# A change to a kernel

A Trainium2 kernel in raw Bass. Each change is traced through the code before it is run; then its result is given, and at the end why.

## The inputs

From the reference program:

~~~python
kernel_name = 'mk_flamingo_gated_d1_seqx_r2_5986d2'
~~~

The reference program's inputs, by name, type and shape:

~~~text
x: float32 [4, 1024, 512]
ctx_1024: float32 [4, 1024, 512]
mask_BxS2_bk0: bool [4, 1024]
g_xattn: float32 [1]
g_ffn: float32 [1]
L0_xattn_rms_scale: float32 [512]
L0_xattn_q_w: float32 [4, 512, 128]
L0_xattn_kv_w: float32 [2, 1, 512, 128]
L0_xattn_out_w: float32 [4, 128, 512]
L0_ffn_router_w: float32 [8, 512]
L0_ffn_lora_down: float32 [8, 16, 512]
L0_ffn_lora_up: float32 [8, 512, 16]
~~~

## The kernel

This version passes the check below. Parts that the changes do not touch are left out, as marked.

~~~python
from contextlib import ExitStack
import numpy as np
import concourse.bass as bass
from concourse import mybir
F32 = mybir.dt.float32
F32R = mybir.dt.float32r
U8 = mybir.dt.uint8
I32 = mybir.dt.int32
ALU = mybir.AluOpType
ACT = mybir.ActivationFunctionType
AX = mybir.AxisListType
P = 128
B, S, D = 4, 1024, 512
NH, HD = 4, 128
E, R, TOPK = 8, 16, 2
ER = E * R
KC = D // P
CH = 512
NC = S // CH
T = CH // P
GK = 256
NG = S // GK
# ... lines 23 to 39 left out
def gated_block(nc, x, ctx_in, mask, g_xattn, g_ffn, rms_scale, q_w, kv_w, out_w, router_w,
                lora_down, lora_up, q_table, k_table, out):
    stack = ExitStack()
    with stack:
        def sb(name, shape, dt=F32):
            return stack.enter_context(nc.sbuf_tensor(name, shape, dt))
        def sem(name):
            return stack.enter_context(nc.semaphore(name))
        wq = [sb(f"wq_{p}", [P, KC, NH * HD], F32R) for p in "hl"]
        wkv = [sb(f"wkv_{p}", [P, 2, KC, HD], F32R) for p in "hl"]
# ... lines 50 to 53 left out
        qtab = sb("qtab", [P, 2, S])
        ktab = sb("ktab", [P, 2, CH])
# ... lines 56 to 65 left out
        qT = [sb(f"qT_{p}", [P, NH, CH], F32R) for p in "hl"]
        kT = [sb(f"kT_{p}", [P, S], F32R) for p in "hl"]
        v = [sb(f"v_{p}", [P, S // P, HD], F32R) for p in "hl"]
        q_swap = sb("q_swap", [P, CH])
        q_sin = sb("q_sin", [P, CH])
        q_rot = sb("q_rot", [P, CH])
# ... lines 72 to 76 left out
        bias = sb("bias", [P, S])
# ... lines 78 to 88 left out
        lsum = sb("lsum", [P, NH * T])
        lrec = sb("lrec", [P, NH * T])
# ... lines 91 to 97 stand in the diff
        tp = [stack.enter_context(nc.psum_tensor(f"tp{i}", [P, 512], F32)) for i in range(2)]
        enc = stack.enter_context(nc.psum_tensor("enc", [P, 512], F32))
        tbank, qbank = bank[0:2], bank[2]
# ... lines 101 to 103 left out
        raw_dn = x2[:, 2, :]
        raw_up = x2[:, 3, :].rearrange("p (k n) -> p k n", k=KC)
# ... lines 106 to 116 stand in the diff
            x_in0a x_in0b x_in1a x_in1b ln1_bn ln1_stats ln1_scales xn_ready tx_full tx_hi tx_done ty_full ty_hi ty_done
            q_full q_swapped q_sin_ok q_cos_ok q_sum q_hi q_done
            lg_full lg_min ex_done rec_done nrm_done tp_full tp_hi tp_done pv_full pv_hi pv_done
            op_full res_done ln2_bn ln2_stats ln2_var ln2_scales y_ready aff_ready up_full fin_done stored
            rt_full rt_read rt_neg gate_step compared rank_step rank_ok rt_exp gate_ok dn_full dn_hi dn_done
            ctx_in_s ktab_in mask_b_in bias_ok ctx_bn ctx_stats ctx_rms ctx_inv ctx_normed tc_full tc_hi tc_done
# ... lines 123 to 129 stand in the diff
            return proj, q_swap[:, :], q_sin[:, :], q_rot[:, :]
        def hold(eng, name, value):
            eng.wait_ge(s[name], value)
            eng.sem_inc(s["passed"], 1)
        def load_path(eng, b):
            return eng.value_load(flags[0:1, bass.ds(2 * b, 1)], min_val=0, max_val=1)
        def load_group(eng, b):
            return eng.value_load(flags[0:1, bass.ds(2 * b + 1, 1)], min_val=0, max_val=NG - 1)
# ... lines 138 to 142 left out
        class SHORT:
            nk = GK // P
            unit = 4
            blocks = 1
            bt = GK // P
            ahead = True
        class LONG:
            nk = S // P
            unit = 1
            blocks = 2
# ... lines 153 to 173 left out
        def _(sp):
# ... lines 175 to 180 left out
            def load_x(b, cc, half):
                tiles = slice(half * T // 2, (half + 1) * T // 2)
                sp.dma_start(xb[cc][:, tiles, :], rows(x_rows, b, cc, half * T // 2, T // 2)).then_inc(x_in[cc][half], 16)
            def load_ctx(b, long_path, group):
                def body(path):
# ... lines 186 to 190 left out
                    for k in range(path.blocks):
                        first = group * GK if path is SHORT else k * n
                        if k:
                            sp.wait_ge(s["tc_full"], b * 8 + 4)
                            sp.wait_ge(s["k_sum"], b * 2 + 1)
                        sp.dma_start(ctx_raw[:, 0:path.bt, :],
                                     ctx_in[bass.ds(b, 1), bass.ds(first, n), :]
# ... lines 198 to 204 stand in the diff
            sp.dma_start(raw_rms, rms_scale.rearrange("(k p) -> k p", p=P)).then_inc(s["raw_aux_in"], 16)
            sp.dma_start(raw_q.rearrange("p h k n -> p (h k) n"),
                         q_w.rearrange("h (k p) n -> p (h k) n", p=P)).then_inc(s["raw_w"], 16)
# ... lines 208 to 214 stand in the diff
            sp.dma_start(raw_dn, lora_down.rearrange("e r d -> (e r) d")).then_inc(s["raw_dn_in"], 16)
            for k in range(KC):
                sp.dma_start(raw_up[:, k, :].rearrange("p (e r) -> p e r", e=E),
                             lora_up[:, k * P:(k + 1) * P, :].rearrange("e p r -> p e r")).then_inc(s["raw_up_in"], 16)
            sp.wait_ge(s["tx_full"], T)
            sp.dma_start(raw_o, out_w.rearrange("h p n -> p h n")).then_inc(s["raw_w"], 16)
            def store(c):
                sp.wait_ge(s["fin_done"], (c + 1) * T + T)
                sp.dma_start(out_rows.rearrange("(c p) d -> p c d", p=P)[:, bass.ds(c * T, T), :], x2[:, :, :])\
                    .then_inc(s["stored"], 16)
            def step(b, cc, first=False, last=False):
                c = b * NC + cc
                if not (first or last):
                    for half in (0, 1):
                        sp.wait_ge(s["res_done"], (c - 1) * T + (half + 1) * T // 2)
# ... lines 230 to 247 left out
            sp.wait_ge(s["stored"], 16 * B * NC)
        @block.gpsimd
        def _(pool):
# ... lines 251 to 267 left out
            pool.drain().then_inc(s["const_ok"], 1)
            def ln1(c, half):
                two = slice(half * T // 2, (half + 1) * T // 2)
                at = c * 6 + half * 3
                hold(pool, "ln1_stats", c * T + (half + 1) * T // 2)
                pool.tensor_scalar(var1[:, two], mv1[:, two, 1], 1.0 + RMS_EPS, LN_EPS * RMS_EPS, ALU.mult, ALU.add)\
                    .then_inc(s["ln1_scales"], 1)
                pool.tensor_scalar(nm1[:, two], mv1[:, two, 0], -1.0, 0.0, ALU.mult, ALU.add).then_inc(s["ln1_scales"], 1)
                pool.wait_ge(s["ln1_scales"], at + 2)
                pool.tensor_tensor(rs1[:, two], var1[:, two], neg_half[:, two], ALU.pow).then_inc(s["ln1_scales"], 1)
            def xn(c, cc, half, reuse):
                hold(pool, "ln1_scales", c * 6 + half * 3 + 3)
                for t in range(half * T // 2, (half + 1) * T // 2):
                    if reuse:
                        hold(pool, "ty_full", (c - 2) * T + t + 1)
                    pool.tensor_scalar(norm[:, t, :], xb[cc][:, t, :], nm1[:, t:t + 1], rs1[:, t:t + 1],
                                       ALU.add, ALU.mult).then_inc(s["xn_ready"], 1)
# ... lines 285 to 292 left out
            def ctx_norm(b, path, k):
                w = 2 // path.blocks
                t0 = k * path.bt
                at = b * 6 + k * 3
                m, var = mvc[:, t0:t0 + path.bt, 0], mvc[:, t0:t0 + path.bt, 1]
                square, total, inv = (smallc[:, t0:t0 + path.bt, i] for i in range(3))
                pool.wait_ge(s["ctx_stats"], b * 8 + (t0 + path.bt) * path.unit)
                pool.tensor_tensor(square, m, m, ALU.mult).then_inc(s["ctx_rms"], w)
                pool.wait_ge(s["ctx_rms"], at + w)
                pool.tensor_tensor(total, square, var, ALU.add).then_inc(s["ctx_rms"], w)
                hold(pool, "ctx_rms", at + 2 * w)
                pool.tensor_scalar(total, total, RMS_EPS, 1.0, ALU.add, ALU.mult).then_inc(s["ctx_rms"], w)
                pool.wait_ge(s["ctx_rms"], at + 3 * w)
                pool.tensor_tensor(inv, total, neg_half[:, 0:path.bt], ALU.pow).then_inc(s["ctx_inv"], w)
                hold(pool, "ctx_inv", b * 2 + (k + 1) * w)
                for j in range(path.bt):
                    pool.tensor_scalar(ctx_raw[:, j, :], ctx_raw[:, j, :], smallc[:, t0 + j, 2:3], 1.0,
                                       ALU.mult, ALU.mult).then_inc(s["ctx_normed"], path.unit)
            def k_sines(b, path, k):
                n = path.bt * P
                w = 2 // path.blocks
                pool.wait_ge(s["k_swapped"], b * 4 + (k + 1) * w * 2)
                pool.wait_ge(s["ktab_in"], 16 * (b * 2 + (k + 1) * w))
                pool.tensor_tensor(q_sin[:, 0:n], q_swap[:, 0:n], ktab[:, 1, 0:n], ALU.mult).then_inc(s["k_sin"], w)
            def router_rank(b):
                n = [0]
                def link(ins):
                    n[0] += 1
                    ins.then_inc(s["rank_step"], 1)
                    pool.wait_ge(s["rank_step"], b * 4 + n[0])
                pool.wait_ge(s["compared"], 2 * (b + 1))
                link(pool.tensor_tensor(cmp[:, 2], cmp[:, 1], lower[:, :, :], ALU.mult))
                link(pool.tensor_tensor(cmp[:, 1], cmp[:, 0], cmp[:, 2], ALU.add))
                link(pool.tensor_tensor(cmp[:, 0, :, 0:4], cmp[:, 1, :, 0:4], cmp[:, 1, :, 4:8], ALU.add))
# ... lines 327 to 336 stand in the diff
                at = (c * T + t) * 3
                hold(pool, "ln2_stats", c * T + t + 1)
                pool.tensor_scalar(m[:, 0:1], mv2[:, t, 1:2], LN_EPS, 1.0, ALU.add, ALU.mult).then_inc(s["ln2_var"], 1)
# ... lines 340 to 342 left out
                pool.tensor_scalar(m[:, 2:3], mv2[:, t, 0:1], -1.0, m[:, 1:2], ALU.mult, ALU.mult).then_inc(s["ln2_var"], 1)
                pool.tensor_scalar(m[:, 3:4], m[:, 1:2], t12[:, 1:2], 1.0, ALU.mult, ALU.add).then_inc(s["ln2_scales"], 1)
                hold(pool, "ln2_var", at + 3)
                pool.tensor_scalar(m[:, 4:5], m[:, 2:3], t12[:, 1:2], 1.0, ALU.mult, ALU.mult).then_inc(s["ln2_scales"], 1)
            def affine(c, t):
                hold(pool, "y_ready", c * T + t + 1)
                pool.tensor_scalar(x2[:, t, :], x2[:, t, :], small2[:, t, 3:4], small2[:, t, 4:5],
# ... lines 350 to 367 stand in the diff
                    pool.wait_ge(s["wo_ok"], NH)
                if path.ahead:
                    normalize(path, c, 1)
                if not last:
                    ln1(c + 1, 0)
# ... lines 373 to 375 left out
                if not last:
                    ln1(c + 1, 1)
                    xn(c + 1, 1 - cc, 1, not first)
                if not path.ahead:
# ... lines 380 to 387 stand in the diff
                    q_sine(c + 1, 1 - cc, 0)
                if not path.ahead:
                    normalize(path, c, 3)
                if not last:
                    q_sine(c + 1, 1 - cc, 1)
            def outputs(path, b, cc, new_keys, first, last):
                c, ncc = b * NC + cc, 1 - cc
                if not last:
                    q_sine(c + 1, ncc, 2)
# ... lines 397 to 401 left out
                if new_keys:
                    k_sines(b + 1, path, 0)
                    if path.blocks == 2:
                        ctx_norm(b + 1, path, 1)
                        k_sines(b + 1, path, 1)
                if new_keys or last:
                    ln2(c, 1)
                if not last:
                    normalize(path, c + 1, 0)
                    if not new_keys:
# ... lines 412 to 423 stand in the diff
            act.activation(t12[:, :], gates_in[:, :], ACT.Tanh).then_inc(s["tanh_ok"], 1)
            def hi(dst, src, wait, at, done, inc=1):
                act.wait_ge(s[wait], at)
                act.activation(dst, src, ACT.Copy).then_inc(s[done], inc)
            def tx_hi(n, tiles=range(T)):
                for t in tiles:
                    hi(xT[0][:, :, t * P:(t + 1) * P], tbank[t % 2][:, :].rearrange("p (k n) -> p k n", k=KC),
                       "tx_full", n * T + t + 1, "tx_hi")
            def ty_hi(c, tiles=range(T)):
                for t in tiles:
                    hi(xT[0][:, :, t * P:(t + 1) * P], tbank[t % 2][:, :].rearrange("p (k n) -> p k n", k=KC),
# ... lines 435 to 446 stand in the diff
                for qt in range(T):
# ... lines 448 to 450 left out
                    act.activation(p, p, ACT.Exp, bias=lmin[:, i:i + 1], scale=-1.0,
                                   accum_out=lsum[:, i:i + 1]).then_inc(s["ex_done"], 1)
            def tp_high(path, c, h, kt):
                slot = (h % 2) * 2 + kt if path.ahead else kt % 4
                hi(pT[0][:, slot, :], tp[kt % 2][:, :], "tp_full", (c * NH + h) * 8 + (kt + 1) * path.unit, "tp_hi", path.unit)
            def pv_high(c, h):
                hi(eT[0][:, h, :], enc[:, :], "pv_full", c * NH + h + 1, "pv_hi")
            def y(c, t):
                act.wait_ge(s["ln2_scales"], (c * T + t) * 2 + 2)
                act.activation(norm[:, t, :], x2[:, t, :], ACT.Identity, bias=small2[:, t, 2:3],
                               scale=small2[:, t, 1:2]).then_inc(s["y_ready"], 1)
            def ctx_high(b, path, k):
                for j in range(path.bt):
                    kt = k * path.bt + j
                    hi(ctx_part(0, path)[:, :, j * P:(j + 1) * P], tbank[kt % 2][:, :].rearrange("p (k n) -> p k n", k=KC),
                       "tc_full", b * 8 + (kt + 1) * path.unit, "tc_hi", path.unit)
            def k_swap_halves(b, path, k):
# ... lines 468 to 475 stand in the diff
                at = b * 2 + (k + 1) * w
                act.wait_ge(s["k_sum"], at)
                act.activation(kT[0][:, k * n:(k + 1) * n], q_rot[:, 0:n], ACT.Copy).then_inc(s["k_hi"], w)
            def v_high(b, path, k):
                w = 2 // path.blocks
                n = path.bt * P
                hi(v[0][:, k * path.bt:(k + 1) * path.bt, :], enc[:, 0:n].rearrange("p (t n) -> p t n", n=HD),
                   "v_full", b * 2 + (k + 1) * w, "v_hi", w)
            def prologue():
                act.wait_ge(s["rms_ok"], 1)
                act.wait_ge(s["raw_w"], 16)
# ... lines 487 to 508 stand in the diff
                for h in range(NH):
                    act.activation(wo[0][:, h, :], raw_o[:, h, :], ACT.Copy, scale=t12[:, 0:1]).then_inc(s["wo_hi"], 1)
            def router_exp(b):
                act.wait_ge(s["rt_neg"], b + 1)
                act.activation(rt[:, 3, :], rt[:, 0, :], ACT.Exp, bias=rt[:, 2, 0:1]).then_inc(s["rt_exp"], 1)
            def down_high(c):
                act.wait_ge(s["dn_full"], c + 1)
                act.activation(dT[0][:, :], qbank[:, :], ACT.Copy, scale=gate[:, 0:1]).then_inc(s["dn_hi"], 1)
            def attention(path, b, cc, first, last):
# ... lines 518 to 529 left out
                def turned(h):
                    if path.ahead:
# ... lines 532 to 537 stand in the diff
                    y(c - 1, T - 2)
# ... lines 539 to 565 left out
            def outputs(path, b, cc, new_keys, first, last):
# ... lines 567 to 578 left out
                if new_keys:
# ... lines 580 to 582 left out
                    if path.blocks == 2:
# ... lines 584 to 586 left out
                        v_high(b + 1, path, 1)
# ... lines 588 to 597 stand in the diff
            down_high(B * NC - 1)
        @block.vector
        def _(dve):
            dve.sem_inc(s["fin_done"], T)
            def lo(dst, src, high, wait, at, done, inc=1):
                dve.wait_ge(s[wait], at)
                dve.tensor_tensor(dst, src, high.bitcast(F32), ALU.subtract).then_inc(s[done], inc)
            def ln1(b, cc, half):
                c = b * NC + cc
                tiles = range(half * T // 2, (half + 1) * T // 2)
                dve.wait_ge(s[f"x_in{cc}{'ab'[half]}"], b * 16 + 16)
                for t in tiles:
                    dve.bn_stats(st6[:, 0, t, :], xb[cc][:, t, :]).then_inc(s["ln1_bn"], 1)
                for t in tiles:
                    hold(dve, "ln1_bn", c * T + t + 1)
                    dve.bn_aggr(mv1[:, t, :], st6[:, 0, t, :]).then_inc(s["ln1_stats"], 1)
            def tx_lo(n, tiles=range(T)):
                for t in tiles:
                    lo(xT[1][:, :, t * P:(t + 1) * P], tbank[t % 2][:, :].rearrange("p (k n) -> p k n", k=KC),
                       xT[0][:, :, t * P:(t + 1) * P], "tx_hi", n * T + t + 1, "tx_done")
            def ty_lo(c, tiles=range(T)):
                for t in tiles:
                    lo(xT[1][:, :, t * P:(t + 1) * P], tbank[t % 2][:, :].rearrange("p (k n) -> p k n", k=KC),
# ... lines 621 to 644 stand in the diff
                o = (h % 2) * 1024 if path.ahead else 0
                for qt in range(T):
                    i = h * T + qt
                    src = lg[:, qt * w:(qt + 1) * w] if path.ahead else lg[:, :]
                    hold(dve, "lg_full", c * 16 + (i | 1 if path.ahead else i) + 1)
                    dve.tensor_tensor_reduce(probs[:, o + qt * w:o + (qt + 1) * w], src, bias[:, 0:w], 1.0, 3.4e38,
                                             ALU.add, ALU.min, lmin[:, i:i + 1]).then_inc(s["lg_min"], 1)
# ... lines 652 to 671 left out
            def ctx_stats(b, path, k):
                w = 2 // path.blocks
                dve.wait_ge(s["ctx_in_s"], 16 * (b * 2 + (k + 1) * w))
                for j in range(path.bt):
                    kt = k * path.bt + j
                    dve.bn_stats(st6[:, 2, j, :], ctx_raw[:, j, :]).then_inc(s["ctx_bn"], path.unit)
                    hold(dve, "ctx_bn", b * 8 + (kt + 1) * path.unit)
                    dve.bn_aggr(mvc[:, kt, :], st6[:, 2, j, :]).then_inc(s["ctx_stats"], path.unit)
            def mask_bias(b, path):
                m = path.nk * P
                dve.wait_ge(s["mask_b_in"], (b + 1) * 16)
                dve.tensor_scalar(bias[:, 0:m], mask_u8[:, 0:m], -FILL, FILL, ALU.mult, ALU.add)\
                    .then_inc(s["bias_ok"], 1)
            def ctx_low(b, path, k):
                for j in range(path.bt):
                    kt = k * path.bt + j
                    lo(ctx_part(1, path)[:, :, j * P:(j + 1) * P], tbank[kt % 2][:, :].rearrange("p (k n) -> p k n", k=KC),
                       ctx_part(0, path)[:, :, j * P:(j + 1) * P], "tc_hi", b * 8 + (kt + 1) * path.unit, "tc_done", path.unit)
            def k_cos(b, path, k, rotations):
                w = 2 // path.blocks
                n = path.bt * P
                at = b * 2 + (k + 1) * w
                if k:
                    dve.wait_ge(s["k_done"], at - w)
# ... lines 696 to 702 stand in the diff
                at = b * 2 + (k + 1) * w
                dve.wait_ge(s["k_cos"], at)
                dve.wait_ge(s["k_sin"], at)
                dve.tensor_tensor(q_rot[:, 0:n], q_rot[:, 0:n], q_sin[:, 0:n], ALU.add).then_inc(s["k_sum"], w)
                dve.wait_ge(s["k_hi"], at)
                dve.tensor_tensor(kT[1][:, k * n:(k + 1) * n], q_rot[:, 0:n],
                                  kT[0][:, k * n:(k + 1) * n].bitcast(F32), ALU.subtract).then_inc(s["k_done"], w)
            def v_low(b, path, k):
                w = 2 // path.blocks
# ... lines 712 to 715 left out
            def router_max(b):
                l = rt[:, 0, :]
                dve.wait_ge(s["rt_full"], b + 1)
                dve.tensor_copy(l, qbank[:, 0:E]).then_inc(s["rt_read"], 1)
# ... lines 720 to 726 left out
                dve.tensor_scalar(rt[:, 2, 0:1], rt[:, 1, 0:1], -1.0, None, ALU.mult).then_inc(s["rt_neg"], 1)
            def router_gate(b):
                dve.wait_ge(s["rank_ok"], b + 1)
                dve.wait_ge(s["rt_exp"], b + 1)
                dve.scalar_tensor_tensor(out=rt[:, 6, :], in0=rt[:, 4, :], scalar=TOPK - 0.5, in1=rt[:, 3, :],
                                         op0=ALU.is_lt, op1=ALU.mult).then_inc(s["gate_step"], 1)
                hold(dve, "gate_step", b * STEPS + 2)
                dve.tensor_reduce(rt[:, 7, 0:1], rt[:, 6, :], AX.X, ALU.add).then_inc(s["gate_step"], 1)
                dve.tensor_tensor(rt[:, 8, :], rt[:, 6, :], own[:, :], ALU.mult).then_inc(s["gate_step"], 1)
                hold(dve, "gate_step", b * STEPS + 4)
                dve.tensor_reduce(rt[:, 7, 1:2], rt[:, 8, :], AX.X, ALU.add).then_inc(s["gate_step"], 1)
                dve.reciprocal(rt[:, 7, 2:3], rt[:, 7, 0:1]).then_inc(s["gate_step"], 1)
                hold(dve, "gate_step", b * STEPS + 6)
                dve.scalar_tensor_tensor(out=gate[:, 0:1], in0=rt[:, 7, 1:2], scalar=rt[:, 7, 2:3],
                                         in1=t12[:, 1:2], op0=ALU.mult, op1=ALU.mult).then_inc(s["gate_ok"], 1)
            def down_low(gates, c):
                dve.wait_ge(s["gate_ok"], gates)
                dve.wait_ge(s["dn_hi"], c + 1)
                dve.scalar_tensor_tensor(out=dT[1][:, :], in0=qbank[:, :], scalar=gate[:, 0:1], in1=dT[0][:, :].bitcast(F32),
                                         op0=ALU.mult, op1=ALU.subtract).then_inc(s["dn_done"], 1)
            def final(c, t):
                dve.wait_ge(s["up_full"], c * T + t + 1)
                dve.wait_ge(s["aff_ready"], c * T + t + 1)
                dve.tensor_tensor(x2[:, t, :], tbank[t % 2][:, :], x2[:, t, :], ALU.add)\
                    .then_inc(s["fin_done"], 1)
            def split_scaled(raw, dst, high, scale, wait, at, done):
                dve.wait_ge(s[wait], at)
# ... lines 754 to 782 stand in the diff
                    .then_inc(s["rt_ok"], 1)
                dve.wait_ge(s["rms_ok"], 1)
                for k in range(KC):
                    split_scaled(raw_q[:, :, k, :], wq[1][:, k, :].rearrange("p (h n) -> p h n", h=NH),
                                 wq[0][:, k, :].rearrange("p (h n) -> p h n", h=NH), rms1[:, k:k + 1], "wq_hi", k + 1, "wq_ok")
                tx_lo(0)
# ... lines 789 to 810 stand in the diff
                    split_scaled(raw_o[:, h, :], wo[1][:, h, :], wo[0][:, h, :], t12[:, 0:1], "wo_hi", h + 1, "wo_ok")
            def attention(path, b, cc, first, last):
                c = b * NC + cc
                n = c + 1
                ncc = 1 - cc
# ... lines 816 to 847 left out
                if not last:
                    ln1(b + cc, ncc, 1)
                weighted(0)
                minima_ahead(2)
                turned(1)
# ... lines 853 to 862 stand in the diff
                minima_ahead(3)
# ... lines 864 to 868 left out
                if not last:
                    q_cos(n, ncc, 0)
# ... lines 871 to 890 left out
            def outputs(path, b, cc, new_keys, first, last):
# ... lines 892 to 899 left out
                if new_keys:
                    mask_bias(b + 1, path)
                residual_stats(0)
                if not last:
                    q_sum(n, 2)
                    if not new_keys:
                        q_low(n, 2)
                    q_cos(n, 1 - cc, 3)
                if new_keys:
                    ctx_low(b + 1, path, 0)
# ... lines 910 to 915 stand in the diff
                    k_cos(b + 1, path, 0, (n + 1) * NH)
                    k_low(b + 1, path, 0)
                    v_low(b + 1, path, 0)
                    if path.blocks == 2:
                        ctx_stats(b + 1, path, 1)
                        ctx_low(b + 1, path, 1)
                        k_cos(b + 1, path, 1, (n + 1) * NH)
                        k_low(b + 1, path, 1)
                        v_low(b + 1, path, 1)
# ... lines 925 to 932 stand in the diff
                if not new_keys:
# ... lines 934 to 938 left out
            ty_lo(B * NC - 1)
            down_low(B, B * NC - 1)
# ... lines 941 to 943 left out
        def _(pe):
            def product(dst, a, b, steps):
                last = None
                for i in range(steps):
                    for j, (p, q) in enumerate(((0, 0), (0, 1), (1, 0))):
                        last = pe.matmul(dst, a(p, i), b(q, i), start=(i == 0 and j == 0),
                                         stop=(i == steps - 1 and j == 2), skip_group_check=True)
                return last
# ... lines 952 to 977 left out
            def down(c, batch=None):
# ... lines 979 to 981 left out
                product(qbank[:, :], lambda p, k: wdn[p][:, k, :], lambda q, k: xT[q][:, k, :], KC)\
                    .then_inc(s["dn_full"], 1)
            def up(c, tiles=range(T)):
                for t in tiles:
# ... lines 986 to 989 left out
                    product(tbank[t % 2][:, :], lambda p, _: dT[p][:, t * P:(t + 1) * P],
# ... lines 991 to 1008 stand in the diff
                pe.wait_ge(s["q_done"], c * NH + h + 1)
                for qt in range(T):
                    i = c * 16 + h * T + qt
                    if h or qt:
                        if path.ahead and h and qt % 2 == 0:
                            pe.wait_ge(s["lg_min"], i - T + 2)
                        elif not path.ahead:
# ... lines 1016 to 1022 left out
            def turn_probs(path, c, h, kt, first):
# ... lines 1024 to 1028 left out
                elif not path.ahead and kt >= 2:
                    pe.wait_ge(s["tp_done"], at + kt - 1)
                elif not path.ahead and h:
# ... lines 1032 to 1037 stand in the diff
                last.then_inc(s["tp_full"], path.unit)
            def weigh_values(path, c, h, kt):
                slot = (h % 2) * 2 + kt if path.ahead else kt % 4
                pe.wait_ge(s["tp_done"], (c * NH + h) * 8 + (kt + 1) * path.unit)
                if kt == 0:
                    if not (isinstance(c, int) and c * NH + h == 0):
# ... lines 1044 to 1098 left out
            def turn_ctx(b, path, k):
                for j in range(path.bt):
# ... lines 1101 to 1104 left out
                    for kk in range(KC):
                        last = turn(tbank[kt % 2][:, kk * P:(kk + 1) * P], ctx_raw[:, j, kk * P:(kk + 1) * P])
                    last.then_inc(s["tc_full"], path.unit)
            def k_proj(b, path, k, rotations):
                w = 2 // path.blocks
                n = path.bt * P
# ... lines 1111 to 1119 stand in the diff
                if k:
                    pe.wait_ge(s["v_done"], b * 2 + k)
                for j in range(path.bt):
                    last = product(enc[:, j * P:(j + 1) * P], lambda p, kk: ctx_part(p, path)[:, kk, j * P:(j + 1) * P],
                                   lambda q, kk: wkv[q][:, 1, kk, :], KC)
                last.then_inc(s["v_full"], w)
            def keys_there(b):
                pe.wait_ge(s["k_done"], (b + 1) * 2)
# ... lines 1128 to 1157 left out
            for k in range(KC):
                pe.transpose(tbank[0][:, k * E:(k + 1) * E], raw_router[:, k * P:(k + 1) * P], ident[0:E, 0:E])
            pe.transpose(tbank[1][:, 0:KC], raw_rms, ident[0:KC, 0:KC]).then_inc(s["aux_full"], 1)
            pe.wait_ge(s["rt_ok"], 2)
# ... lines 1162 to 1178 stand in the diff
                    last = turn(tbank[0][:, k * P:(k + 1) * P], raw_dn[:, k * P:(k + 1) * P])
                last.then_inc(s["dn_w_full"], 1)
                for k in range(KC):
                    last = turn(tbank[1][:, k * P:(k + 1) * P], raw_up[:, k, :])
                last.then_inc(s["up_w_full"], 1)
                pe.wait_ge(s["dn_w_ok"], 1)
                pe.wait_ge(s["up_w_ok"], 1)
# ... lines 1186 to 1212 left out
~~~

## The check

Each version is built for the chip and then run in the instruction-level simulator with its race detector on. The run must end, and the outputs must be finite and agree with the reference within bounds. A version can fail by a data race, a semaphore race, a deadlock, NaN or inf, wrong values, a read of memory that it has not written, or a refusal by the build. The simulator fills memory that was never written with NaN and refuses most reads of bytes that still belong to an earlier tile.

## Change 1, to the kernel above

~~~diff
--- before.py
+++ after.py
@@ -91,7 +91,8 @@
         rt = sb("rt", [P, 16, E])
         cmp = sb("cmp", [P, 3, E, E])
         gate = sb("gate", [P, 1])
-        flag_f = sb("flag_f", [1, 3 * B * NG])
+        flag_f = sb("flag_f", [B, 2, NG + 2])
+        flags_b = sb("flags_b", [B, 2], I32)
         flags = sb("flags", [1, 2 * B], I32)
         bank = [stack.enter_context(nc.psum_tensor(f"bank{i}", [P, 512], F32)) for i in range(3)]
         lg = stack.enter_context(nc.psum_tensor("lg", [P, 1024], F32))
@@ -106,11 +107,13 @@
         raw_router = q_swap[0:E, :]
         raw_rms = q_sin[0:KC, 0:P]
         ctxT = [p.rearrange("p s n -> p (s n)") for p in (pT[0][:, :, :], pT[1][:, :, :])]
+        def keys_bank(b):
+            return tbank[0] if is_start(b) else qbank
         def ctx_part(p, path):
             n = path.bt * P
             return ctxT[p][:, 0:KC * n].rearrange("p (k n) -> p k n", k=KC)
         ctx_raw = probs[:, 2048:4096].rearrange("p (t d) -> p t d", t=4)
-        mask_row = bias[0:1, :].bitcast(U8)
+        mask_rows = bias[0:B, 0:S // 4].bitcast(U8)
         names = """passed g_in raw_w raw_kv_in raw_dn_in raw_up_in raw_aux_in tab_in mask_in ident_ok const_ok tanh_ok
             aux_full rms_ok rt_ok dn_w_full dn_w_hi dn_w_ok up_w_full up_w_hi up_w_ok wq_hi wq_ok wo_hi wo_ok
             wkv_hi wkv_ok flags_ok flag_step const_step
@@ -123,7 +126,12 @@
             k_full k_swapped k_sin k_cos k_sum k_hi k_done v_full v_hi v_done"""
         s = {n: sem("s_" + n) for n in names.split()}
         block = stack.enter_context(nc.Block())
-        def rotation(h):
+        FLAG_STEPS = NG + 5
+        def is_start(n):
+            return isinstance(n, int) and n == 0
+        def rotation(n, h):
+            if is_start(n):
+                return (qbank, tp[0], tp[1], qbank)[h][:, :], q_swap[:, :], q_sin[:, :], q_rot[:, :]
             proj = (qbank[:, :], qbank[:, :], lg[:, 0:512], lg[:, 512:1024])[h]
             if h == 2:
                 return proj, probs[:, 0:512], probs[:, 1024:1536], probs[:, 1536:2048]
@@ -198,7 +206,7 @@
                                      .rearrange("o (t p) d -> p (o t) d", p=P)).then_inc(s["ctx_in_s"], 16 * (2 // path.blocks))
                         sp.dma_start(ktab[:, :, 0:n], k_table[:, :, bass.ds(first, n)]).then_inc(s["ktab_in"], 16 * (2 // path.blocks))
                 either(sp, long_path, body)
-            sp.dma_start(mask_row, mask.rearrange("b s -> (b s)").rearrange("(o n) -> o n", o=1)).then_inc(s["mask_in"], 16)
+            sp.dma_start(mask_rows, mask).then_inc(s["mask_in"], 16)
             load_x(0, 0, 0)
             load_x(0, 0, 1)
             sp.dma_start(raw_router, router_w).then_inc(s["raw_aux_in"], 16)
@@ -208,7 +216,10 @@
             sp.dma_start(raw_kv.rearrange("p c k n -> p (c k) n"),
                          kv_w.rearrange("c o (k p) n -> p (c o k) n", p=P)).then_inc(s["raw_kv_in"], 16)
             sp.dma_start(qtab[:, :, :], q_table).then_inc(s["tab_in"], 16)
-            sp.wait_ge(s["flags_ok"], 1)
+            sp.wait_ge(s["flag_step"], FLAG_STEPS)
+            for b in range(B):
+                sp.dma_start(flags[:, 2 * b:2 * b + 2], flags_b[b:b + 1, :]).then_inc(s["flags_ok"], 16)
+            sp.wait_ge(s["flags_ok"], 16 * B)
             load_ctx(0, load_path(sp, 0), load_group(sp, 0))
             load_x(0, 1, 0)
             load_x(0, 1, 1)
@@ -327,10 +338,10 @@
                 link(pool.tensor_tensor(cmp[:, 0, :, 4:6], cmp[:, 0, :, 0:2], cmp[:, 0, :, 2:4], ALU.add))
                 pool.tensor_tensor(rt[:, 4, :].rearrange("p (e o) -> p e o", o=1), cmp[:, 0, :, 4:5], cmp[:, 0, :, 5:6],
                                    ALU.add).then_inc(s["rank_ok"], 1)
-            def q_sine(c, cc, h):
-                pool.wait_ge(s["q_swapped"], (c * NH + h + 1) * 2)
-                _, swapped, sines, _ = rotation(h)
-                pool.tensor_tensor(sines, swapped, qtab[:, 1, cc * CH:(cc + 1) * CH], ALU.mult)\
+            def q_sine(n, ncc, h):
+                pool.wait_ge(s["q_swapped"], (n * NH + h + 1) * 2)
+                _, swapped, sines, _ = rotation(n, h)
+                pool.tensor_tensor(sines, swapped, qtab[:, 1, ncc * CH:(ncc + 1) * CH], ALU.mult)\
                     .then_inc(s["q_sin_ok"], 1)
             def ln2(c, t):
                 m = small2[:, t, :]
@@ -350,18 +361,22 @@
                                    ALU.mult, ALU.add).then_inc(s["aff_ready"], 1)
             def prologue():
                 pool.wait_ge(s["tanh_ok"], 1)
-                pool.wait_ge(s["tab_in"], 16)
                 for half in (0, 1):
                     ln1(0, half)
                     xn(0, 0, half, False)
-                for h in range(NH):
-                    q_sine(0, 0, h)
-                pool.wait_ge(s["flags_ok"], 1)
+                pool.wait_ge(s["flags_ok"], 16 * B)
             def start(path):
-                for k in range(path.blocks):
-                    ctx_norm(0, path, k)
-                    k_sines(0, path, k)
+                ctx_norm(0, path, 0)
+                pool.wait_ge(s["tab_in"], 16)
+                q_sine(0, 0, 0)
+                k_sines(0, path, 0)
+                if path.blocks == 2:
+                    ctx_norm(0, path, 1)
+                    k_sines(0, path, 1)
+                q_sine(0, 0, 1)
+                q_sine(0, 0, 2)
                 normalize(path, 0, 0)
+                q_sine(0, 0, 3)
             def attention(path, b, cc, first, last):
                 c = b * NC + cc
                 if first:
@@ -380,8 +395,8 @@
                     normalize(path, c, 1)
                 normalize(path, c, 2)
                 if not first:
-                    affine(c - 1, T - 2)
-                    affine(c - 1, T - 1)
+                    for t in range(1, T):
+                        affine(c - 1, t)
                 if path.ahead:
                     normalize(path, c, 3)
                 if not last:
@@ -412,12 +427,11 @@
                         ln2(c, 1)
                 ln2(c, 2)
                 ln2(c, 3)
-                for t in range(T - 2):
-                    affine(c, t)
+                affine(c, 0)
             prologue()
             pipeline(pool, start, attention, outputs)
-            affine(B * NC - 1, T - 2)
-            affine(B * NC - 1, T - 1)
+            for t in range(1, T):
+                affine(B * NC - 1, t)
         @block.scalar
         def _(act):
             act.wait_ge(s["g_in"], 32)
@@ -435,12 +449,12 @@
                        "ty_full", c * T + t + 1, "ty_hi")
             def q_swap_halves(n, h):
                 act.wait_ge(s["q_full"], n * NH + h + 1)
-                proj, swapped, _, _ = rotation(h)
+                proj, swapped, _, _ = rotation(n, h)
                 act.activation(swapped[0:64, :], proj[64:128, :], ACT.Copy).then_inc(s["q_swapped"], 1)
                 act.activation(swapped[64:128, :], proj[0:64, :], ACT.Copy).then_inc(s["q_swapped"], 1)
             def q_high(n, h):
                 act.wait_ge(s["q_sum"], n * NH + h + 1)
-                act.activation(qT[0][:, h, :], rotation(h)[3], ACT.Copy).then_inc(s["q_hi"], 1)
+                act.activation(qT[0][:, h, :], rotation(n, h)[3], ACT.Copy).then_inc(s["q_hi"], 1)
             def exps(path, c, h):
                 w = path.nk * P
                 o = (h % 2) * 1024 if path.ahead else 0
@@ -468,8 +482,9 @@
                 w = 2 // path.blocks
                 n = path.bt * P
                 act.wait_ge(s["k_full"], b * 2 + (k + 1) * w)
-                act.activation(q_swap[0:64, 0:n], qbank[64:128, 0:n], ACT.Copy).then_inc(s["k_swapped"], w)
-                act.activation(q_swap[64:128, 0:n], qbank[0:64, 0:n], ACT.Copy).then_inc(s["k_swapped"], w)
+                bank = keys_bank(b)
+                act.activation(q_swap[0:64, 0:n], bank[64:128, 0:n], ACT.Copy).then_inc(s["k_swapped"], w)
+                act.activation(q_swap[64:128, 0:n], bank[0:64, 0:n], ACT.Copy).then_inc(s["k_swapped"], w)
             def k_high(b, path, k):
                 w = 2 // path.blocks
                 n = path.bt * P
@@ -487,22 +502,26 @@
                 for k in range(KC):
                     act.activation(wq[0][:, k, :].rearrange("p (h n) -> p h n", h=NH), raw_q[:, :, k, :], ACT.Copy,
                                    scale=rms1[:, k:k + 1]).then_inc(s["wq_hi"], 1)
+                tx_hi(0)
                 act.wait_ge(s["raw_kv_in"], 16)
                 for k in range(KC):
                     act.activation(wkv[0][:, :, k, :], raw_kv[:, :, k, :], ACT.Copy,
                                    scale=rms1[:, k:k + 1]).then_inc(s["wkv_hi"], 1)
-                tx_hi(0)
-                for h in range(NH):
-                    q_swap_halves(0, h)
-                    q_high(0, h)
-                act.wait_ge(s["flags_ok"], 1)
+                act.wait_ge(s["flags_ok"], 16 * B)
             def start(path):
+                q_swap_halves(0, 0)
+                q_high(0, 0)
                 for k in range(path.blocks):
                     ctx_high(0, path, k)
                     k_swap_halves(0, path, k)
                     k_high(0, path, k)
                     v_high(0, path, k)
+                q_swap_halves(0, 1)
+                q_high(0, 1)
                 exps(path, 0, 0)
+                for h in (2, 3):
+                    q_swap_halves(0, h)
+                    q_high(0, h)
                 hi(wdn[0][:, :, :], tbank[0][:, :].rearrange("p (k n) -> p k n", k=KC), "dn_w_full", 1, "dn_w_hi")
                 hi(wup[0][:, :], tbank[1][:, :], "up_w_full", 1, "up_w_hi")
                 act.wait_ge(s["raw_w"], 32)
@@ -532,6 +551,8 @@
                         for kt in range(path.nk):
                             tp_high(path, c, h, kt)
                 exps_ahead(1)
+                if cc:
+                    y(c - 1, 1)
                 turned(0)
                 if not first:
                     ty_hi(c - 1, (0,))
@@ -588,10 +609,9 @@
                     y(c, 1)
                 if not last:
                     exps(path, c + 1, 0)
-                if not new_keys:
-                    y(c, 1)
             prologue()
             pipeline(act, start, attention, outputs)
+            y(B * NC - 1, 1)
             y(B * NC - 1, T - 2)
             y(B * NC - 1, T - 1)
             ty_hi(B * NC - 1)
@@ -621,24 +641,26 @@
                        xT[0][:, :, t * P:(t + 1) * P], "ty_hi", c * T + t + 1, "ty_done")
             def q_cos(n, ncc, h):
                 i = n * NH + h
-                if h == 3:
+                if is_start(n) and h == 1:
+                    dve.wait_ge(s["k_done"], 2)
+                if h == 3 and not is_start(n):
                     dve.wait_ge(s["q_done"], i - 1)
                 elif not (isinstance(i, int) and i == 0):
                     dve.wait_ge(s["q_done"], i)
                 dve.wait_ge(s["q_swapped"], (i + 1) * 2)
-                proj, _, _, rotated = rotation(h)
+                proj, _, _, rotated = rotation(n, h)
                 dve.tensor_tensor(rotated, proj, qtab[:, 0, ncc * CH:(ncc + 1) * CH], ALU.mult)\
                     .then_inc(s["q_cos_ok"], 1)
             def q_sum(n, h):
                 i = n * NH + h
                 dve.wait_ge(s["q_cos_ok"], i + 1)
                 dve.wait_ge(s["q_sin_ok"], i + 1)
-                _, _, sines, rotated = rotation(h)
+                _, _, sines, rotated = rotation(n, h)
                 dve.tensor_tensor(rotated, rotated, sines, ALU.add).then_inc(s["q_sum"], 1)
             def q_low(n, h):
                 i = n * NH + h
                 dve.wait_ge(s["q_hi"], i + 1)
-                dve.tensor_tensor(qT[1][:, h, :], rotation(h)[3], qT[0][:, h, :].bitcast(F32), ALU.subtract)\
+                dve.tensor_tensor(qT[1][:, h, :], rotation(n, h)[3], qT[0][:, h, :].bitcast(F32), ALU.subtract)\
                     .then_inc(s["q_done"], 1)
             def minima(path, c, h):
                 w = path.nk * P
@@ -696,7 +718,7 @@
                 dve.wait_ge(s["q_done"], rotations)
                 dve.wait_ge(s["k_swapped"], at * 2)
                 dve.wait_ge(s["ktab_in"], 16 * at)
-                dve.tensor_tensor(q_rot[:, 0:n], qbank[:, 0:n], ktab[:, 0, 0:n], ALU.mult).then_inc(s["k_cos"], w)
+                dve.tensor_tensor(q_rot[:, 0:n], keys_bank(b)[:, 0:n], ktab[:, 0, 0:n], ALU.mult).then_inc(s["k_cos"], w)
             def k_low(b, path, k):
                 w = 2 // path.blocks
                 n = path.bt * P
@@ -754,29 +776,28 @@
                 dve.scalar_tensor_tensor(out=dst, in0=raw, scalar=scale, in1=high.bitcast(F32),
                                          op0=ALU.mult, op1=ALU.subtract).then_inc(s[done], 1)
             def path_flags():
-                f = flag_f[:, :].rearrange("o (a b g) -> o a b g", a=3, b=B)
+                attended, number = flag_f[:, 0, :], flag_f[:, 1, :]
                 count = [0]
                 def link(ins):
                     count[0] += 1
                     ins.then_inc(s["flag_step"], 1)
                     dve.wait_ge(s["flag_step"], count[0])
                 dve.wait_ge(s["mask_in"], 16)
-                link(dve.tensor_reduce(f[:, 0], mask_row.rearrange("o (b g k) -> o b g k", b=B, g=NG), AX.X, ALU.max))
+                link(dve.tensor_reduce(attended[:, 0:NG], mask_rows.rearrange("b (g k) -> b g k", g=NG), AX.X, ALU.max))
                 for g in range(NG):
-                    link(dve.tensor_scalar(f[:, 1, :, g], f[:, 0, :, g], float(g), None, ALU.mult))
-                link(dve.tensor_reduce(f[:, 2, :, 0], f[:, 0], AX.X, ALU.add))
-                link(dve.tensor_reduce(f[:, 2, :, 1], f[:, 1], AX.X, ALU.add))
-                link(dve.tensor_scalar(f[:, 2, :, 2], f[:, 2, :, 1], float(NG - 1), None, ALU.min))
-                o = flags[:, :].rearrange("o (b a) -> o b a", a=2)
-                link(dve.tensor_scalar(o[:, :, 0], f[:, 2, :, 0], 1.0, None, ALU.not_equal))
-                dve.tensor_copy(o[:, :, 1], f[:, 2, :, 2]).then_inc(s["flags_ok"], 1)
+                    link(dve.tensor_scalar(number[:, g:g + 1], attended[:, g:g + 1], float(g), None, ALU.mult))
+                link(dve.tensor_reduce(flag_f[:, :, NG], flag_f[:, :, 0:NG], AX.X, ALU.add))
+                link(dve.tensor_scalar(number[:, NG + 1:NG + 2], number[:, NG:NG + 1], float(NG - 1), None, ALU.min))
+                link(dve.tensor_scalar(flags_b[:, 0:1], attended[:, NG:NG + 1], 1.0, None, ALU.not_equal))
+                link(dve.tensor_copy(flags_b[:, 1:2], number[:, NG + 1:NG + 2]))
+                assert count[0] == FLAG_STEPS
             def prologue():
                 path_flags()
-                ln1(0, 0, 0)
-                ln1(0, 0, 1)
                 dve.wait_ge(s["aux_full"], 1)
                 aux = tbank[0][:, 0:KC * E].rearrange("p (k n) -> p k n", k=KC)
                 dve.tensor_scalar(rms1[:, :], tbank[1][:, 0:KC], 1.0, None, ALU.add).then_inc(s["rms_ok"], 1)
+                ln1(0, 0, 0)
+                ln1(0, 0, 1)
                 dve.tensor_copy(wrt[0][:, :, :], aux).then_inc(s["rt_ok"], 1)
                 dve.wait_ge(s["rt_ok"], 1)
                 dve.tensor_tensor(wrt[1][:, :, :], aux, wrt[0][:, :, :].bitcast(F32), ALU.subtract)\
@@ -789,22 +810,29 @@
                 for k in range(KC):
                     split_scaled(raw_kv[:, :, k, :], wkv[1][:, :, k, :], wkv[0][:, :, k, :], rms1[:, k:k + 1],
                                  "wkv_hi", k + 1, "wkv_ok")
+                dve.wait_ge(s["const_ok"], 1)
+                dve.wait_ge(s["flags_ok"], 16 * B)
+            def first_query(h):
+                q_cos(0, 0, h)
+                q_sum(0, h)
+                q_low(0, h)
+            def start(path):
+                ctx_stats(0, path, 0)
+                mask_bias(0, path)
                 dve.wait_ge(s["tab_in"], 16)
-                for h in range(NH):
-                    q_cos(0, 0, h)
-                    q_sum(0, h)
-                    q_low(0, h)
-            def start(path):
+                first_query(0)
                 for k in range(path.blocks):
-                    ctx_stats(0, path, k)
+                    if k:
+                        ctx_stats(0, path, k)
                     ctx_low(0, path, k)
-                    k_cos(0, path, k, NH)
+                    k_cos(0, path, k, 1)
                     k_low(0, path, k)
                     v_low(0, path, k)
-                dve.wait_ge(s["const_ok"], 1)
-                mask_bias(0, path)
+                first_query(1)
                 minima(path, 0, 0)
+                first_query(2)
                 inverses(0, 0)
+                first_query(3)
                 lo(wdn[1][:, :, :], tbank[0][:, :].rearrange("p (k n) -> p k n", k=KC), wdn[0][:, :, :], "dn_w_hi", 1, "dn_w_ok")
                 lo(wup[1][:, :], tbank[1][:, :], wup[0][:, :], "up_w_hi", 1, "up_w_ok")
                 for h in range(NH):
@@ -853,10 +881,10 @@
                 if not last:
                     tx_lo(n, (0, 1))
                 inverses_ahead(2)
-                if not last:
-                    tx_lo(n, (2, 3))
                 if cc:
                     router_gate(b)
+                if not last:
+                    tx_lo(n, (2, 3))
                 if not first:
                     down_low(b + cc, c - 1)
                 weighted(1)
@@ -910,6 +938,8 @@
                     q_low(n, 2)
                 if not last:
                     q_sum(n, 3)
+                    if not new_keys:
+                        minima(path, n, 0)
                     q_low(n, 3)
                 if new_keys:
                     residual_stats(1)
@@ -925,8 +955,6 @@
                     minima(path, n, 0)
                     residual_stats(2)
                 else:
-                    if not last:
-                        minima(path, n, 0)
                     residual_stats(1)
                 if not last:
                     inverses(n, 0)
@@ -991,18 +1019,22 @@
                             lambda q, _: wup[q][:, :], 1).then_inc(s["up_full"], 1)
             def q_proj(n, h):
                 pe.wait_ge(s["tx_done"], (n + 1) * T)
-                start = isinstance(n, int) and n == 0
-                if h < 2 and not (start and h == 0):
+                if is_start(n):
+                    if h == 3:
+                        pe.wait_ge(s["q_swapped"], 2)
+                        pe.wait_ge(s["q_cos_ok"], 1)
+                elif h < 2:
                     pe.wait_ge(s["q_swapped"], (n * NH + h) * 2)
                     pe.wait_ge(s["q_cos_ok"], n * NH + h)
-                elif h >= 2 and not start:
+                else:
                     pe.wait_ge(s["lg_min"], n * 16)
-                product(rotation(h)[0], lambda p, k: wq[p][:, k, h * HD:(h + 1) * HD],
+                product(rotation(n, h)[0], lambda p, k: wq[p][:, k, h * HD:(h + 1) * HD],
                         lambda q, k: xT[q][:, k, :], KC).then_inc(s["q_full"], 1)
             def first_logits(path, n):
-                pe.wait_ge(s["q_swapped"], (n + 1) * NH * 2)
-                pe.wait_ge(s["q_cos_ok"], (n + 1) * NH)
-                pe.wait_ge(s["q_done"], n * NH + 3)
+                if not is_start(n):
+                    pe.wait_ge(s["q_swapped"], (n + 1) * NH * 2)
+                    pe.wait_ge(s["q_cos_ok"], (n + 1) * NH)
+                    pe.wait_ge(s["q_done"], n * NH + 3)
                 logits(path, n, 0)
             def logits(path, c, h):
                 w = path.nk * P
@@ -1032,6 +1064,9 @@
                     pe.wait_ge(s["tp_done"], at)
                 elif not first:
                     pe.wait_ge(s["res_done"], c * T)
+                else:
+                    pe.wait_ge(s["q_swapped"], 3 * 2)
+                    pe.wait_ge(s["q_cos_ok"], 3)
                 for qt in range(T):
                     pe.wait_ge(s["nrm_done"], c * 16 + h * T + qt + 1)
                     last = turn(tp[kt % 2][:, qt * P:(qt + 1) * P], probs[:, o + qt * w + kt * P:o + qt * w + (kt + 1) * P])
@@ -1111,9 +1146,9 @@
                 pe.wait_ge(s["tc_done"], b * 8 + (k + 1) * path.bt * path.unit)
                 if k:
                     pe.wait_ge(s["k_cos"], b * 2 + k)
-                else:
+                elif not is_start(b):
                     pe.wait_ge(s["q_cos_ok"], rotations)
-                product(qbank[:, 0:n], lambda p, kk: wkv[p][:, 0, kk, :], lambda q, kk: ctx_part(q, path)[:, kk, :], KC)\
+                product(keys_bank(b)[:, 0:n], lambda p, kk: wkv[p][:, 0, kk, :], lambda q, kk: ctx_part(q, path)[:, kk, :], KC)\
                     .then_inc(s["k_full"], w)
             def v_proj(b, path, k):
                 w = 2 // path.blocks
@@ -1162,17 +1197,22 @@
             pe.wait_ge(s["rms_ok"], 1)
             tx(0)
             pe.wait_ge(s["wq_ok"], KC)
-            for h in range(NH):
-                q_proj(0, h)
+            q_proj(0, 0)
             pe.wait_ge(s["wkv_ok"], KC)
-            pe.wait_ge(s["flags_ok"], 1)
+            pe.wait_ge(s["flags_ok"], 16 * B)
             def start(path):
                 for k in range(path.blocks):
+                    if k:
+                        pe.wait_ge(s["k_cos"], 1)
+                        pe.wait_ge(s["k_swapped"], 2)
                     turn_ctx(0, path, k)
-                    k_proj(0, path, k, 2)
+                    k_proj(0, path, k, None)
                     v_proj(0, path, k)
+                q_proj(0, 1)
                 keys_there(0)
                 first_logits(path, 0)
+                q_proj(0, 2)
+                q_proj(0, 3)
                 pe.wait_ge(s["raw_dn_in"], 16)
                 pe.wait_ge(s["raw_up_in"], 16 * KC)
                 for k in range(KC):
~~~

### Trace

1. The diff, hunk by hunk:
   - Buffers: `flag_f` becomes [B,2,NG+2]; `flags_b` [B,2] is new; `mask_rows` is `bias[0:B, 0:S // 4]` viewed as U8.
   - `keys_bank`, `is_start` and `rotation(n, h)`: at chunk 0 the query heads go to qbank, tp0, tp1, qbank, all with q_swap/q_sin/q_rot. Batch-0 keys go to tbank[0].
   - SP: mask DMA reshaped; four flag DMAs increment `flags_ok` by 16 each.
   - Pool: prologue queries move into `start`; affine tiles 1 to 3 move to the next attention.
   - ACT: `tx_hi(0)` goes before wkv; queries interleave with keys; `y(.,1)` moves for cc=0 chunks and the last chunk.
   - DVE: new `path_flags`; `ln1` goes after `rms_ok`; `first_query`; `router_gate` before `tx_lo(n,(2,3))`; `minima(n,0)` before `q_low(n,3)`.
   - PE: new waits in `q_proj`, `first_logits`, `turn_probs`, `k_proj` and `start`.

2. Flags. The links are one max reduce, NG=4 multiplies, one add reduce, one min, one not_equal and one copy: 9 = NG+5 = `FLAG_STEPS`. Shapes: `mask_rows` is 256 fp32 = 1024 bytes on 4 partitions, reduced as [4,4,256] to [4,4]. `flag_f[:, :, 0:NG]` [4,2,4] reduces to [4,2]. Each link waits for its own step.
   SP waits 9 before reading `flags_b`, then the DMAs give 4*16 = 64 = `16 * B`. Can a partial count pass? The Trainium skill says only the full DMA increment proves landing; 64 is reachable only when all four have finished. All five engines wait 64. DVE now waits too, which it needs, since DMA writes `flags`. Closed.

3. `bias` holds the mask until `mask_bias(0, path)`, now earlier in DVE's stream. The reduce that reads it was waited on in link 1. `mask_b_in` comes from the load body; that load is not in the printed part after the block loop, and its exact line is left out.

4. Prologue order. DVE's `ln1` now sits behind `aux_full`; PE's aux transposes need raw_aux and ident, not ln1. ACT does wq, `tx_hi(0)`, wkv; DVE does wq, `tx_lo(0)`, wkv: the same order.
   Can raw_o's increments meet ACT's `wait_ge(s["raw_w"], 16)`? SP issues raw_o after `tx_full` = 4; tiles 2 and 3 reuse the two tbanks, and `tx_hi` follows ACT's raw_w wait. The tx wait itself is left out, but that order is unaltered.
   Does raw_o overwrite raw_kv, whose read now follows tx? The placement lines are left out; the `tx_full` wait with pool's `wo_ok` wait is consistent with norm.

5. Start, head 0. ACT writes q_swap, Pool writes q_sin, DVE writes q_rot, ACT's `q_high` waits q_sum 1, DVE's `q_low` waits q_hi 1. Pool runs `ctx_norm(0)` first, fed by DVE's `ctx_stats` placed before `first_query(0)`. No cycle.
   The keys then reuse q_swap: ACT writes after `q_high(0,0)` waited q_sum 1, hence after Pool's read. q_sin: `k_sines` waits k_swapped, behind that same q_sum. q_rot: `k_cos(0, path, k, 1)` waits q_done 1, behind q_hi. Closed.

6. Keys in tbank[0]. `k_proj` waits tc_done for the whole block (LONG: 4), so the ctx tiles have been drained. Does `turn_ctx(0, path, 1)` then overwrite keys still being read? PE waits k_cos 1 and k_swapped 2; LONG has w=1, so those are both ACT halves and the DVE read. Closed. SHORT has no second block.
   The dn weights later take tbank[0]; PE passed `keys_there(0)`, k_done 2, after every key read. ACT's swap and DVE's cos do not share the bank in time, since k_cos waits k_swapped.
   In LONG, SP waits tc_full 4 and k_sum 1 inside the load; k_sum 1 now needs head 0 only, whose inputs SP issued earlier.

7. Heads 1 to 3. Head 1: `q_proj(0,1)` fills fresh tp[0]. ACT's swap follows `k_high`, which waited the final k_sum, so k_sin's q_swap read is done. Pool's q_sin write sits behind q_swapped 4. `q_cos` h=1 waits k_done 2, so q_rot's last key readers are done.
   Order: DVE does head 1, minima, head 2, inverses, head 3. ACT does head 1, exps, heads 2 and 3. Pool does sines 1, 2, `normalize(0,0)`, sine 3. PE does q1, logits 0, q2, q3. Minima need lg_full after q1; exps need lg_min; head 2 needs ACT after exps; normalize needs inverses, before DVE's head 3. No cycle.
   Shared buffers in heads 2 and 3: ACT's previous `q_high` waited q_sum, and `q_cos` waits q_done i; its start branch covers h=3 with q_done 3.

8. PSUM for those heads. q3 overwrites head 0 in qbank behind q_swapped 2 and q_cos_ok 1. tp[0] and tp[1] go to `turn_probs` in attention 0: the else branch waits q_swapped 6 and q_cos_ok 3, covering heads 1 and 2. The opening conditions there are left out; the first turn, kt=0, h=0, covers both banks in PE order. qbank next takes `q_proj(1,0)`, which waits q_swapped 8 and q_cos_ok 4. lg holds no query at the start, so skipping three waits in `first_logits` is sound; logits still waits q_done 1.

9. Minima earlier. At n≥1 without new keys, DVE does q_low 2, q_sum 3, minima, q_low 3. PE's first logits need q_done 4n+3, which q_low 2 gives, and cos/swap for all four heads, already issued. q_low 3 is not needed. Minima overwrite probs[0:2048], used by head 2; q_low 2 waited q_hi, and q_low 2's own read is behind the minima's hold on lg_full, since PE's first logits wait q_done 4n+3, so those readers are done. Head 3's q_rot is untouched. ACT's `q_high` 3 needs only q_sum. Closed.

10. y and affine order. A cc=0 chunk has y(c,1) in the next attention under `if cc`; a chunk with new keys keeps it in outputs; the last has it after the pipeline. Tiles stay 0,1,2,3, so y_ready counts hold. ln2(c,1) is issued in outputs, before the wait. Pool's `xn` holds ty_full before overwriting norm.
    Affine: tile 0 in outputs, 1 to 3 later, counts in order. Could DVE's `final(c-1,1)` precede the inverses that Pool's `normalize(path, c, 2)` needs? For SHORT, `inverses_ahead(2)` precedes `down_low`, without which up cannot run. The LONG order and the place of finals are left out; this remains a risk.

11. `router_gate` passes `tx_lo(n,(2,3))`. It needs rank_ok and rt_exp; the printed rank code waits compared, and rt_exp waits rt_neg, neither on that tx. Of the drains, PE tiles 2 and 3 need only those of tiles 0 and 1. No cycle shown.

12. Weighing. No fault follows from printed lines. The riskiest new access is PE's turn into tp[0]/tp[1], which held heads 1 and 2; `pe.wait_ge(s["q_cos_ok"], 3)` with q_swapped 6 closes it. The remaining doubt is a hang through the moved affines on LONG. The forecast is that the version passes.

Verdict before the run: it passes the check (chance of passing: 77 in 100).

### Result

The version passed the check.

## Why change 1 passed

A near version failed with a data race:

~~~text
RaceCondition: Single-core race (core 0)
READ(flags) without proper synchronization with prior op WRITE(flags) that updates s_flags_ok to 16, but this READ only waited on s_flags_ok >= 0. The prior op is SDMA packets on HWDGE queue of SP (qSPDynamicHW) engines 0,1 (#8 on engine 0).
Prior Instruction I-61 :  SP DMACopy wait:S[s_flag_step]>=9 out=[dt.int32@flags_set:[[8, 1], [1, 2], [1, 1]]] in=[dt.int32@flags_b_set:[[2, 1], [1, 2], [1, 1]]] queue=qSPDynamicHW mode=Copy oob_is_err=True cce_op=AluOpType.bypass single_packet=False ant_dge_precooked=False  update:S[s_flags_ok]+=16
[cut]
~~~

From that version to this one:

~~~diff
--- before.py
+++ after.py
@@ -812,4 +812,5 @@
                                  "wkv_hi", k + 1, "wkv_ok")
                 dve.wait_ge(s["const_ok"], 1)
+                dve.wait_ge(s["flags_ok"], 16 * B)
             def first_query(h):
                 q_cos(0, 0, h)
~~~

The change fills `flags` by DMA instead of by a DVE write. DVE used to produce the flags itself, ending with `dve.tensor_copy(o[:, :, 1], f[:, 2, :, 2]).then_inc(s["flags_ok"], 1)`. Now SP waits `flag_step` 9 and issues four DMAs, each adding 16 to `flags_ok`, so DVE has become a reader of memory that another queue writes.

The easiest break is therefore DVE's own read of the flags. The line that keeps it right is `dve.wait_ge(s["flags_ok"], 16 * B)` at the end of DVE's prologue. The value 64 can be reached only when all four DMAs have finished, which agrees with the Trainium skill: only the full increment means that the data has landed.

The near version lacks exactly that line. Its message names I-61, the SP DMA that waits `s_flag_step` >= 9 and copies from `flags_b_set`, and says the READ of `flags` "only waited on s_flags_ok >= 0". The message is cut before the reader. Since only DVE's wait differs, the reader is likely DVE's flag load through `load_path`. DVE's wait on `flag_step` inside `path_flags` orders only the source `flags_b`, not the copy into `flags`.

On a chip. No chip run of this version is shown, and a pass in the simulator leaves that open.

The trace in hindsight. The forecast was right. Step 2 decided it: it noted that "DVE now waits too, which it needs, since DMA writes `flags`", and recounted 9 flag steps and 64, which hold. Two steps are wrong in detail, without effect on the verdict. Step 1 says that affine tiles 1 to 3 move and that `first_logits` and `k_proj` get new waits: only tile 1 moves, since tiles 2 and 3 stood in the next attention before, and both functions only skip waits at the start. Step 9 says that the minima overwrite probs[0:2048]: by `probs[:, o + qt * w:o + (qt + 1) * w]` head 0 writes probs[0:1024] in SHORT and probs[0:4096] in LONG. Step 3 left the load of the mask to an unseen line, step 4 rested partly on left-out placement and tx lines, step 8 on the left-out opening conditions of `turn_probs`, and step 10 on the unseen order of LONG. The result settles the doubt of step 10 about a hang for the inputs that were run, and shows no race from the omissions in steps 3, 4 and 8.

To carry over. When values that an engine wrote itself come instead from a DMA on another queue, check that every engine reading them, the former writer included, waits for the full sum of the DMA increments before its first read, directly or through an engine that has waited for it.
